# A change to a kernel

A Trainium2 kernel in Tile. Each change is traced through the code before it is run; then its result is given, and at the end why.

## The inputs

The reference program's inputs, by name, type and shape:

~~~text
x: float32 [8, 512, 256]
ctx_1024: float32 [8, 512, 256]
mask_1x1xSxS2_ik0: int32 [1, 1, 512, 512]
g_xattn: float32 [1]
g_ffn: float32 [1]
L0_xattn_wq: float32 [256, 256]
L0_xattn_bq: float32 [256]
L0_xattn_wk: float32 [256, 256]
L0_xattn_bk: float32 [256]
L0_xattn_wv: float32 [256, 256]
L0_xattn_bv: float32 [256]
L0_xattn_wo: float32 [256, 256]
L0_xattn_bo: float32 [256]
L0_ffn_router_w: float32 [256, 8]
L0_ffn_router_b: float32 [8]
L0_ffn_expert_up: float32 [8, 1024, 256]
L0_ffn_expert_down: float32 [8, 256, 1024]
~~~

## The kernel

This version passes the check below. Parts that the changes do not touch are left out, as marked.

~~~python
from collections import deque
from contextlib import ExitStack
# ... lines 3 to 8 stand in the diff
I32 = mybir.dt.int32
U32 = mybir.dt.uint32
BF16 = mybir.dt.bfloat16
AF = mybir.ActivationFunctionType
ALU = mybir.AluOpType
AX = mybir.AxisListType
PSUM = bass.MemoryType.PSUM
P = 128
B, S, D = 8, 512, 256
H, DH = 16, 16
E, FF = 8, 1024
DC = D // P
QT = S // P
FC = FF // P
EPS = 1e-5
NEG = -1e9
WINDOW = P
RSQRT_MAGIC = 1597463007.0
# ... lines 27 to 32 stand in the diff
def flamingo_layer(ctx: ExitStack, tc: tile.TileContext, a: dict, out: bass.AP):
    nc = tc.nc
    const = ctx.enter_context(tc.tile_pool(name="const", bufs=1))
# ... lines 36 to 54 stand in the diff
    bo = fixed([P, D], "bo")
    rw = fixed([P, DC, E], "rw")
    rb = fixed([P, E], "rb")
    gates = fixed([P, 2], "gates")
    tg = fixed([P, 2], "tg")
# ... lines 60 to 69 left out
    ident = fixed([P, P], "ident")
# ... lines 71 to 73 left out
    iota_i = fixed([P, E], "iota_i", I32)
    nc.gpsimd.iota(iota_i, pattern=[[1, E]], base=0, channel_multiplier=0)
    iota = fixed([P, E], "iota")
    nc.vector.tensor_copy(iota, iota_i)
    nc.scalar.activation(tg, gates, AF.Tanh)
    before = fixed([P, P], "before")
    nc.gpsimd.memset(before, 1.0)
    nc.gpsimd.affine_select(
        out=before, in_=before, pattern=[[1, P]], compare_op=ALU.is_gt, fill=0.0, base=0, channel_multiplier=-1
# ... lines 83 to 93 stand in the diff
    ident_v = ident.rearrange("p (g r i) -> p g r i", r=2, i=DH)
    for r in range(2):
        nc.vector.tensor_reduce(half[:, r : r + 1], ident_v[:, :, r, :], AX.XY, ALU.add)
    load_w("wqT")
    wkv = fixed([P, DC, 2 * D], "wkv")
    for i, n in enumerate(("wkT", "wvT")):
        nc.sync.dma_start(out=wkv[:, :, i * D : (i + 1) * D], in_=a[n].rearrange("(c p) d -> p c d", p=P))
        w[n] = wkv[:, :, i * D : (i + 1) * D]
    load_w("woT")
    own_i = fixed([P, 1], "own_i", I32)
# ... lines 104 to 110 stand in the diff
    act = fixed([P, S], "act")
    first = fixed([P, 1], "first")
# ... lines 113 to 119 stand in the diff
        nc.vector.memset(ones_b, 1.0)
        dropped = mk.tile([P, QT, S], BF16, tag="dropped", name="dropped")
        nc.vector.tensor_scalar(dropped, mask_i, 0.0, None, ALU.is_equal)
        n_ps = ps_mask.tile([P, S], F32, tag="n", name="n_ps")
        for t in range(QT):
            nc.tensor.matmul(n_ps, lhsT=ones_b, rhs=dropped[:, t, :], start=(t == 0), stop=(t == QT - 1))
        nc.vector.tensor_scalar(act, n_ps, float(S), None, ALU.is_lt)
# ... lines 127 to 150 left out
    def shared(p2, small, bank):
# ... lines 152 to 171 left out
        def normalized_T(b, which, dst, also=None):
            said = {}
            def stats():
                said["mv"], said["rstd"] = layernorm_scale(b, which)
                said["xn"] = p2.tile([P, QT, D], F32, tag="xn", name=f"xn_{which}_{b}", bufs=1)
            def scale(t):
                nc.vector.tensor_scalar(
                    said["xn"][:, t, :], xs[b][:, t, :],
                    said["mv"][:, t, 0:1], said["rstd"][:, t : t + 1], ALU.subtract, ALU.mult,
                )
            def turn(c):
                ps = bank(f"xnT_ps_{which}_{b}_{c}")
                for t in range(QT):
                    nc.tensor.transpose(ps[:, t * P : (t + 1) * P], said["xn"][:, t, c * P : (c + 1) * P], ident)
                nc.scalar.copy(dst[:, c, :], ps)
            return (
                [stats]
                + [lambda t=t: scale(t) for t in range(QT)]
                + ([lambda: also(said["xn"])] if also else [])
                + [lambda c=c: turn(c) for c in range(DC)]
            )
        def over_e(ap):
            return ap.unsqueeze(2).to_broadcast([P, QT, E])
        def over_t(ap):
            return ap.unsqueeze(1).to_broadcast([P, QT, E])
        def finish(b):
            x2T = p2.tile([P, DC, S], F32, tag="xnT", name=f"x2T{b}", bufs=1)
            said = {}
            def t3(name, dtype=F32):
                return small.tile([P, QT, E], dtype, tag=name, name=f"{name}{b}", bufs=2)
            def t2(name):
# ... lines 203 to 208 stand in the diff
                for t in range(QT):
                    for dc in range(DC):
                        nc.tensor.matmul(
                            ps[:, t * E : (t + 1) * E], lhsT=x2T[:, dc, t * P : (t + 1) * P], rhs=rw[:, dc, :],
                            start=(dc == 0), stop=(dc == DC - 1),
                        )
                lg = t3("lg")
                nc.vector.tensor_tensor(
                    lg, ps[:, : QT * E].rearrange("p (t e) -> p t e", e=E), over_t(rb), ALU.add
# ... lines 218 to 228 left out
                top = t3("top")
# ... lines 230 to 241 left out
                nc.vector.tensor_tensor(both, picks[0], picks[1], ALU.add)
                said["top"], said["picks"], said["both"] = top, picks, both
            def place():
                both = said["both"].rearrange("p t e -> p (t e)")
                ps = bank(f"place_ps{b}")
                n = QT * E
                nc.tensor.matmul(ps[:, :n], lhsT=before, rhs=both, start=True, stop=True)
                nc.tensor.matmul(ps[:, n : 2 * n], lhsT=ones, rhs=both, start=True, stop=True)
                place = t3("place")
# ... lines 251 to 273 stand in the diff
                said["raw"] = p2.tile([P, S], F32, tag="raw", name=f"raw_{b}_{c}_{r}")
                nc.scalar.copy(said["raw"], av)
            def turn():
                ps = bank(f"o_ps_{b}_{c}_{r}")
                for t in range(QT):
                    nc.tensor.transpose(ps[:, t * P : (t + 1) * P], said["raw"][:, t * P : (t + 1) * P], ident)
                parts = ps.rearrange("p (t j i) -> p t j i", t=QT, i=2 * DH)
                rinv = small.tile([P, QT, 4], F32, tag="rinv", name=f"rinv_{b}_{c}_{r}")
                nc.vector.reciprocal(rinv, parts[:, :, :, DH])
                nc.vector.tensor_tensor(
                    o.rearrange("p t (c j r) d -> p t c j r d", c=2, r=2)[:, :, c, :, r, :],
                    parts[:, :, :, :DH], rinv.unsqueeze(3).to_broadcast([P, QT, 4, DH]), ALU.mult,
                )
            return [fetch, turn]
        def project_out(b, t, o):
            said = {}
            def turn():
                row = o[:, t].rearrange("p h d -> p (h d)")
                ps = bank(f"oT_ps_{b}_{t}")
                for c in range(DC):
                    nc.tensor.transpose(ps[:, c * P : (c + 1) * P], row[:, c * P : (c + 1) * P], ident)
                oT = p2.tile([P, DC, P], F32, tag="oT", name=f"oT_{b}_{t}")
                nc.scalar.copy(oT.rearrange("p c q -> p (c q)"), ps[:, :D])
                said["oT"] = oT
            def add():
                ps = bank(f"proj_ps_{b}_{t}")
                for c in range(DC):
                    nc.tensor.matmul(
                        ps[:, :D], lhsT=said["oT"][:, c, :], rhs=w["woT"][:, c, :],
                        start=(c == 0), stop=(c == DC - 1),
                    )
                y = p2.tile([P, D], F32, tag="y", name=f"y_{b}_{t}")
                nc.vector.tensor_tensor(y, ps[:, :D], bo, ALU.add)
                nc.vector.scalar_tensor_tensor(
                    xs[b][:, t, :], y, tg[:, 0:1], xs[b][:, t, :], ALU.mult, ALU.add
# ... lines 309 to 314 stand in the diff
        small = pool("near_small", 4)
        hold = pool("near_hold", 1)
        ps_s = pool("near_ps_s", 4, space=PSUM)
        ps_g = pool("near_ps_g", 3, space=PSUM)
        ps_av = pool("near_ps_av", 1, space=PSUM)
# ... lines 320 to 325 stand in the diff
            window_i[0:1, 0:1], engines=(mybir.EngineType.SP,), min_val=0, max_val=S - WINDOW,
            skip_runtime_bounds_check_because="it is the lesser of the first key and S - WINDOW",
        )
        wins = {}
        def load_win(b):
            t = p2.tile([P, DC, WINDOW], F32, tag="win", name=f"win{b}", bufs=3)
            nc.sync.dma_start(
                out=t, in_=a["ctxT"][b].rearrange("(c p) s -> p c s", p=P)[:, :, bass.ds(at, WINDOW)]
            )
            wins[b] = t
        load_win(0)
        load_win(1)
        kept = held([P, 1], "kept")
        here = held([P, 1], "here")
        nc.vector.tensor_scalar(here, own, window, None, ALU.add)
        eq = held([P, S], "eq")
        nc.vector.tensor_scalar(eq, keys, here, None, ALU.is_equal)
        nc.vector.tensor_tensor_reduce(eq, eq, act, scale=1.0, scalar=0.0, op0=ALU.mult, op1=ALU.max, accum_out=kept)
        diag = held([P, P], "diag")
        nc.vector.tensor_scalar(diag, ident, kept, None, ALU.mult)
        row_ps = bank("row_ps")
        nc.tensor.matmul(row_ps[:, :P], lhsT=ones, rhs=diag, start=True, stop=True)
        lead = held([P, 1], "lead")
        nc.vector.tensor_tensor(lead, here, first, ALU.is_equal)
        drop = held([P, P], "drop")
        nc.vector.tensor_scalar(drop, row_ps[:, :P], -1.0, 1.0, ALU.mult, ALU.add)
        pick = held([P, P], "pick")
        nc.vector.scalar_tensor_tensor(pick, drop, lead, diag, ALU.mult, ALU.add)
        bvk = held([P, D], "bvk")
        nc.vector.tensor_scalar(bvk, bv, kept, None, ALU.mult)
        vals = [held([P, H, 2 * DH], f"nv{i}") for i in range(3)]
        for t in vals:
            nc.vector.memset(t[:, :, DH:], 1.0)
            nc.vector.tensor_scalar(t[:, :, DH:], t[:, :, DH:], kept, None, ALU.mult)
        less = held([P, 2], "less")
        ident_j = ident.rearrange("p (j i) -> p i j", i=2 * DH)
        for i in range(2):
            nc.vector.tensor_reduce(less[:, i : i + 1], ident_j[:, DH * i, :], AX.X, ALU.add)
        nc.vector.tensor_scalar(less, less, -1.0, None, ALU.mult)
        bks = held([P, 2, DC], "bks")
        for i in range(2):
# ... lines 367 to 376 stand in the diff
            q = p2.tile([P, DC, S], F32, tag="q", name=f"n_q{b}")
            k = p2.tile([P, DC, 2, WINDOW], F32, tag="k", name=f"n_k{b}")
            km = p2.tile([P, DC, 2, WINDOW], F32, tag="km", name=f"n_km{b}")
            v = vals[b % 3]
            made[b] = (q, k, km, v)
            said = {}
            def keys_values():
                ps = bank(f"kv_ps{b}")
                for dc in range(DC):
                    nc.tensor.matmul(
                        ps, lhsT=wins[b][:, dc, :], rhs=wkv[:, dc, :], start=(dc == 0), stop=(dc == DC - 1)
                    )
                said["kn"] = p2.tile([P, D], F32, tag="kn", name=f"kn{b}")
                nc.scalar.copy(said["kn"], ps[:, :D])
                nc.vector.scalar_tensor_tensor(
                    v[:, :, :DH], ps[:, D:].rearrange("p (h d) -> p h d", d=DH), kept,
                    bvk.rearrange("p (h d) -> p h d", d=DH), ALU.mult, ALU.add,
                )
            def keys_T():
                ps = bank(f"k_ps{b}")
                for c in range(DC):
                    nc.tensor.matmul(
                        ps[:, c * WINDOW : (c + 1) * WINDOW], lhsT=said["kn"][:, c * P : (c + 1) * P], rhs=pick,
# ... lines 400 to 407 left out
            def queries(c):
                ps = bank(f"q_ps{b}_{c}")
                for dc in range(DC):
                    nc.tensor.matmul(
                        ps, lhsT=w["wqT"][:, dc, c * P : (c + 1) * P], rhs=xnT[:, dc, :],
                        start=(dc == 0), stop=(dc == DC - 1),
                    )
                nc.scalar.activation(q[:, c, :], ps, AF.Identity, bias=bqs[:, c : c + 1], scale=1.0 / DH**0.5)
            return (
                [keys_values]
                + normalized_T(b, "a", xnT)
                + [keys_T]
                + [lambda c=c: queries(c) for c in range(DC)]
# ... lines 421 to 427 stand in the diff
                for j in range(4):
                    rows_j = slice(32 * j, 32 * j + 32)
                    nc.tensor.matmul(
                        ps[j][:, u], lhsT=q[rows_j, c, t * P : (t + 1) * P], rhs=k[rows_j, c], start=True, stop=True
                    )
            for j in range(4):
                nc.vector.tensor_reduce(
# ... lines 435 to 450 stand in the diff
            pT = p2.tile([P, 4, S], F32, tag="pT", name=f"n_pT{b}_{c}_{i}")
            ps = [ps_s.tile([P, S], F32, tag="s", name=f"w_ps{b}_{c}_{i}_{j}") for j in range(4)]
# ... lines 453 to 459 stand in the diff
            return pT
        def weigh(b, c, i, pT):
            av = ps_av.tile([P, S], F32, tag="av", name=f"n_av{b}_{c}_{i}")
            for j in range(4):
                nc.tensor.matmul(
                    av[32 * j : 32 * j + 32, :], lhsT=made[b][3][:, 8 * c + 2 * j + 1 - i, :], rhs=pT[:, j, :],
# ... lines 466 to 468 left out
        steps, queue = deque(), deque()
        outs = {}
        def weigh_and_divide(b, c, i, pT):
            av = weigh(b, c, i, pT)
            if (c, i) == (0, 0):
                outs[b] = p2.tile([P, QT, H, DH], F32, tag="o", name=f"n_o{b}", bufs=1)
            steps.extend(divide(b, c, 1 - i, av, outs[b]))
            if (c, i) == (1, 1):
# ... lines 477 to 482 stand in the diff
        behind = None
        for b in range(-1, B):
            if 0 <= b and b + 2 < B:
                load_x(b + 2)
                load_win(b + 2)
                queue.extend(prepare(b + 2))
            if b == -1:
                load_x(1)
            for g in range(4):
                c, i = g // 2, g % 2
                if b >= 0:
                    pT = weights_T(b, c, i)
                fill = -(-len(queue) // (4 - g))
                runs = []
                if behind is not None:
                    runs.append(lambda now=behind: weigh_and_divide(*now))
                if b + 1 < B:
# ... lines 500 to 504 left out
                behind = (b, c, i, pT) if b >= 0 else None
                per = -(-fill // max(len(runs), 1))
                for run in runs:
                    run()
                    while steps:
                        steps.popleft()()
# ... lines 511 to 518 stand in the diff
        p4 = pool("att4", 3)
        small = pool("small", 4)
        vpool = pool("values", 1)
        ps_s = pool("ps_s", 3, space=PSUM)
        ps_g = pool("ps_g", 3, space=PSUM)
        ps_av = pool("ps_av", 2, space=PSUM)
        def bank(name):
            return ps_g.tile([P, 512], F32, tag="g", name=name)
        layernorm_scale, normalized_T, finish, divide, project_out = shared(p2, small, bank)
        ctxs = {}
        def load_ctx(b):
            t = p2.tile([P, DC, S], F32, tag="ctxT", name=f"ctxT{b}")
            nc.sync.dma_start(out=t, in_=a["ctxT"][b].rearrange("(c p) s -> p c s", p=P))
            ctxs[b] = t
        vals = [vpool.tile([P, QT, H, 2 * DH], F32, tag=f"v{i}", name=f"v{i}") for i in range(2)]
# ... lines 534 to 539 stand in the diff
        some = vpool.tile([P, QT], F32, tag="some", name="some")
        nc.vector.tensor_reduce(some, negm, AX.X, ALU.max)
        nc.vector.tensor_scalar(some, some, NEG / 2, None, ALU.is_gt)
        some_ps = bank("some_ps")
        for t in range(QT):
            diag = small.tile([P, P], F32, tag="diag", name=f"diag{t}")
            nc.vector.tensor_scalar(diag, ident, some[:, t : t + 1], None, ALU.mult)
            nc.tensor.matmul(some_ps[:, t * P : (t + 1) * P], lhsT=ones, rhs=diag, start=True, stop=True)
# ... lines 548 to 591 left out
        def scores(b, h, t):
            q, kT, _ = qkv[b]
# ... lines 594 to 607 left out
        def turn_weights(b, h, t, pe, pT, on_vector):
# ... lines 609 to 611 left out
            src = ps.rearrange("p (k q) -> p k q", q=P)
            dst = pT[:, :, t * P : (t + 1) * P]
# ... lines 614 to 625 left out
        soon, steps = deque(), deque()
# ... lines 627 to 635 left out
        def third_stage():
# ... lines 637 to 641 left out
            if k == QT - 1 and h % 8 >= 6:
# ... lines 643 to 646 left out
                if (h // 8, h % 2) == GROUPS[-1]:
                    for t in range(QT):
                        steps.extend(project_out(b, t, o))
                    steps.extend(finish(b))
                    if b + 2 < B:
                        steps.extend(prepare(b + 2))
        for step in prepare(0):
            step()
        n = 0
        for b in range(B):
            if b + 1 < B:
                load_x(b + 1)
                load_ctx(b + 1)
            if b == 0:
                steps.extend(prepare(1))
            for c, r in GROUPS:
                for h in range(8 * c + r, 8 * c + 8, 2):
                    for t in range(QT):
                        scored.append((b, h, t, scores(b, h, t)))
                        if weighing:
# ... lines 667 to 679 left out
        while weighing:
            third_stage()
        while soon or steps:
            (soon or steps).popleft()()
    is_near = nc.values_load(
        near_i[0:1, 0:1], min_val=0, max_val=1, skip_runtime_bounds_check_because="it is a product of comparisons"
# ... lines 686 to 840 stand in the diff
    from concourse.bass_utils import run_bass_kernel_spmd
    def flat(name, *shape):
        return np.ascontiguousarray(inputs[name]).reshape(*shape)
    def turned(name, *axes):
        return np.ascontiguousarray(np.asarray(inputs[name]).transpose(*axes))
    given = {
        "x": flat("x", B * S, D),
        "ctxT": turned("ctx_1024", 0, 2, 1),
# ... lines 849 to 874 left out
~~~

## The check

Each version is built for the chip and then run in the instruction-level simulator with its race detector on. The run must end, and the outputs must be finite and agree with the reference within bounds. A version can fail by a data race, a semaphore race, a deadlock, NaN or inf, wrong values, a read of memory that it has not written, or a refusal by the build. The simulator fills memory that was never written with NaN and refuses most reads of bytes that still belong to an earlier tile. Tile gives a tile its slot at its first write; tiles of one tag take their slots in the order in which the code first writes them, while other ready work may be reordered; a deadlock over slots is found when the kernel is built.

## Change 1, to the kernel above

~~~diff
--- before.py
+++ after.py
@@ -3,6 +3,7 @@
 import concourse.bass as bass
 import concourse.tile as tile
 from concourse import mybir
+from concourse.ap import dram_disjoint_views
 from concourse.masks import make_identity
 from concourse._compat import with_exitstack
 F32 = mybir.dt.float32
@@ -27,6 +28,8 @@
 TOKENS = B * S
 GROUP = 2 * P
 SLOTS = (2 * TOKENS + E * (GROUP - 1)) // GROUP
+EARLY = B - 2
+EARLY_SLOTS = -(-(EARLY * S * 2 - E * (GROUP - 1)) // GROUP)
 TABLE = TOKENS // GROUP
 TABLES = (E - 1) * TABLE + SLOTS
 @with_exitstack
@@ -36,19 +39,27 @@
     keep = ctx.enter_context(tc.tile_pool(name="keep", bufs=1))
     def fixed(shape, name, dtype=F32):
         return const.tile(shape, dtype, tag=name, name=name)
-    xs = [keep.tile([P, QT, D], F32, tag=f"x{b}", name=f"x{b}") for b in range(B)]
+    xs = {}
     rows = tc.dram_tile([TOKENS, D], F32, name="rows")
     table = tc.dram_tile([TABLES * GROUP, 2], F32, name="table")
+    table_parts = dram_disjoint_views(table, B * QT * 2)
+    out_parts = dram_disjoint_views(out, 2)
     def token_rows(ap, b):
         return ap[b * S : (b + 1) * S, :].rearrange("(t p) d -> p t d", p=P)
     def load_x(b):
+        xs[b] = keep.tile([P, QT, D], F32, tag="x", name=f"x{b}", bufs=4)
         nc.sync.dma_start(out=xs[b], in_=token_rows(a["x"], b))
     load_x(0)
     w = {}
     for n in ("wqT", "woT"):
         w[n] = fixed([P, DC, D], n)
-    mask_i = fixed([P, QT, S], "mask_i", I32)
-    nc.sync.dma_start(out=mask_i, in_=a["mask"].rearrange("(t p) k -> p t k", p=P))
+    early = ExitStack()
+    mk = early.enter_context(tc.tile_pool(name="mask", bufs=1))
+    def load_mask(pool):
+        t = pool.tile([P, QT, S], I32, tag="mask_i", name="mask_i")
+        nc.sync.dma_start(out=t, in_=a["mask"].rearrange("(t p) k -> p t k", p=P))
+        return t
+    mask_i = load_mask(mk)
     bq = fixed([P, DC], "bq")
     bk = fixed([P, DC], "bk")
     bv = fixed([P, D], "bv")
@@ -83,11 +94,26 @@
     )
     tokens_i = fixed([P, B * QT], "tokens_i", I32)
     nc.gpsimd.iota(tokens_i, pattern=[[P, B * QT]], base=0, channel_multiplier=1)
-    tokens = fixed([P, B * QT], "tokens")
-    nc.vector.tensor_copy(tokens, tokens_i)
-    none = fixed([P, TABLES * GROUP // P, 2], "none")
+    entry = fixed([P, B * QT, 2, 2], "entry")
+    for i in range(2):
+        nc.gpsimd.tensor_copy(entry[:, :, i, 0], tokens_i)
+    place_i = fixed([P, B * QT, 2], "place_i", I32)
+    none = mk.tile([P, TABLES * GROUP // P, 2], F32, tag="none", name="none")
     nc.gpsimd.memset(none, float(TOKENS))
     nc.sync.dma_start(out=table.rearrange("(p n) c -> p n c", p=P), in_=none)
+    lower = fixed([P, E, E], "lower")
+    nc.gpsimd.memset(lower, 1.0)
+    nc.gpsimd.affine_select(
+        out=lower, in_=lower, pattern=[[1, E], [-1, E]], compare_op=ALU.is_gt, fill=0.0, base=0, channel_multiplier=0
+    )
+    full_i = fixed([P, TABLE], "full_i", I32)
+    nc.gpsimd.iota(full_i, pattern=[[GROUP, TABLE]], base=0, channel_multiplier=0)
+    full = fixed([P, TABLE], "full")
+    nc.gpsimd.tensor_copy(full, full_i)
+    slot_i = fixed([P, SLOTS], "slot_i", I32)
+    nc.gpsimd.iota(slot_i, pattern=[[1, SLOTS]], base=0, channel_multiplier=0)
+    slot = fixed([P, SLOTS], "slot")
+    nc.gpsimd.tensor_copy(slot, slot_i)
     filled = keep.tile([P, E], F32, tag="filled", name="filled")
     nc.vector.tensor_scalar(filled, iota, float(TOKENS), None, ALU.mult)
     half = fixed([P, 2], "half")
@@ -104,7 +130,7 @@
     nc.gpsimd.iota(own_i, pattern=[[0, 1]], base=0, channel_multiplier=1)
     own = fixed([P, 1], "own")
     nc.vector.tensor_copy(own, own_i)
-    keys_i = fixed([P, S], "keys_i", I32)
+    keys_i = mk.tile([P, S], I32, tag="keys_i", name="keys_i")
     nc.gpsimd.iota(keys_i, pattern=[[1, S]], base=0, channel_multiplier=0)
     keys = fixed([P, S], "keys")
     nc.vector.tensor_copy(keys, keys_i)
@@ -113,7 +139,7 @@
     window = fixed([P, 1], "window")
     window_i = fixed([P, 1], "window_i", I32)
     near_i = fixed([P, 1], "near_i", I32)
-    with tc.tile_pool(name="mask", bufs=1) as mk, tc.tile_pool(name="ps_mask", bufs=1, space=PSUM) as ps_mask:
+    with early, tc.tile_pool(name="ps_mask", bufs=1, space=PSUM) as ps_mask:
         def column(name, n=1):
             return mk.tile([P, n], F32, tag=name, name=name)
         ones_b = mk.tile([P, P], BF16, tag="ones_b", name="ones_b")
@@ -203,6 +229,7 @@
                 return small.tile([P, QT], F32, tag=name, name=f"{name}{b}", bufs=2)
             def keep_rows(xn):
                 nc.sync.dma_start(out=token_rows(rows, b), in_=xn)
+            def keep_x():
                 nc.sync.dma_start(out=token_rows(out, b), in_=xs[b])
             def route():
                 ps = bank(f"route_ps{b}")
@@ -251,23 +278,22 @@
                 for t in range(QT):
                     nc.vector.tensor_tensor(place[:, t, :], ps[:, t * E : (t + 1) * E], filled, ALU.add)
                     nc.vector.tensor_tensor(filled, ps[:, n + t * E : n + (t + 1) * E], filled, ALU.add)
-                entry = small.tile([P, QT, 2, 2], F32, tag="entry", name=f"entry{b}", bufs=2)
+                mine = slice(b * QT, (b + 1) * QT)
                 at = small.tile([P, QT, 2], F32, tag="at", name=f"at{b}", bufs=2)
-                at_i = small.tile([P, QT, 2], I32, tag="at_i", name=f"at_i{b}", bufs=2)
                 for i in range(2):
                     c = t3(f"at{i}")
                     nc.vector.tensor_tensor(c, said["picks"][i], place, ALU.mult)
                     nc.vector.tensor_reduce(at[:, :, i], c, AX.X, ALU.add)
-                    nc.vector.tensor_copy(entry[:, :, i, 0], tokens[:, b * QT : (b + 1) * QT])
-                    nc.vector.tensor_scalar(entry[:, :, i, 1], said["top"][:, :, i], tg[:, 1:2], None, ALU.mult)
-                nc.vector.tensor_copy(at_i, at)
-                for t in range(QT):
+                    nc.vector.tensor_scalar(entry[:, mine, i, 1], said["top"][:, :, i], tg[:, 1:2], None, ALU.mult)
+                nc.vector.tensor_copy(place_i[:, mine, :], at)
+                for t in range(b * QT, (b + 1) * QT):
                     for i in range(2):
                         nc.gpsimd.indirect_dma_start(
-                            out=table[:, :], out_offset=bass.IndirectOffsetOnAxis(ap=at_i[:, t, i : i + 1], axis=0),
+                            out=table_parts[2 * t + i][:, :],
+                            out_offset=bass.IndirectOffsetOnAxis(ap=place_i[:, t, i : i + 1], axis=0),
                             in_=entry[:, t, i, :], in_offset=None,
                         )
-            return normalized_T(b, "f", x2T, keep_rows) + [route, place]
+            return [keep_x] + normalized_T(b, "f", x2T, keep_rows) + [route, place]
         def divide(b, c, r, av, o):
             said = {}
             def fetch():
@@ -309,6 +335,167 @@
                 )
             return [turn, add]
         return layernorm_scale, normalized_T, finish, divide, project_out
+    def experts(pool, half_bank, bank):
+        plans = pool("plan", 1)
+        weights = pool("weights", 3)
+        gather = pool("gather", 3)
+        hpool = pool("hT", 2)
+        tables, loaded, fetched, turned, made = {}, {}, {}, {}, {}
+        def plan(k):
+            n = (EARLY_SLOTS, SLOTS - EARLY_SLOTS)[k]
+            said = {}
+            def planned(shape, name, dtype=F32):
+                return plans.tile(shape, dtype, tag=f"{name}{k}", name=f"{name}{k}")
+            def count():
+                count = planned([P, E], "count")
+                nc.vector.scalar_tensor_tensor(count, iota, -float(TOKENS), filled, ALU.mult, ALU.add)
+                if k == 0:
+                    nc.vector.tensor_scalar(count, count, 1.0 - GROUP, None, ALU.add)
+                more = planned([P, E, TABLE], "more")
+                nc.vector.tensor_tensor(
+                    more, count.unsqueeze(2).to_broadcast([P, E, TABLE]),
+                    full.unsqueeze(1).to_broadcast([P, E, TABLE]), ALU.is_gt,
+                )
+                groups = planned([P, E], "groups")
+                nc.vector.tensor_reduce(groups, more, AX.X, ALU.add)
+                if k == 1:
+                    nc.vector.tensor_tensor(groups, groups, tables["done"], ALU.subtract)
+                ahead = planned([P, E, E], "ahead")
+                nc.vector.tensor_tensor(ahead, lower, groups.unsqueeze(1).to_broadcast([P, E, E]), ALU.mult)
+                begin = planned([P, E], "begin")
+                nc.vector.tensor_reduce(begin, ahead, AX.X, ALU.add)
+                past = planned([P, n, E], "past")
+                nc.vector.tensor_tensor(
+                    past, slot[:, :n].unsqueeze(2).to_broadcast([P, n, E]), begin.unsqueeze(1).to_broadcast([P, n, E]),
+                    ALU.is_ge,
+                )
+                whose = planned([P, n], "whose")
+                nc.vector.tensor_reduce(whose, past, AX.X, ALU.add)
+                whose_i = planned([P, n], "whose_i", I32)
+                nc.vector.tensor_scalar(whose_i, whose, -1.0, None, ALU.add)
+                line = planned([P, E], "line")
+                nc.vector.scalar_tensor_tensor(line, iota, float(TABLE), begin, ALU.mult, ALU.subtract)
+                if k == 1:
+                    nc.vector.tensor_tensor(line, line, tables["done"], ALU.add)
+                mine = planned([P, E], "mine")
+                nc.vector.scalar_tensor_tensor(mine, begin, own, line, ALU.is_le, ALU.mult)
+                far = planned([P, 1], "far")
+                nc.vector.tensor_reduce(far, mine, AX.X, ALU.max)
+                line_i = planned([P, 1], "line_i", I32)
+                nc.vector.tensor_tensor(line_i, far, own, ALU.add)
+                said["line_i"], said["whose_i"] = line_i, whose_i
+                listed = gather.tile([n, GROUP, 2], F32, tag="listed", name=f"listed{k}", bufs=1)
+                nc.gpsimd.indirect_dma_start(
+                    out=listed.rearrange("s n c -> s (n c)"), out_offset=None,
+                    in_=table.rearrange("(r n) c -> r (n c)", n=GROUP),
+                    in_offset=bass.IndirectOffsetOnAxis(ap=line_i[:n, :], axis=0),
+                )
+                said["listed"] = listed
+                if k == 0:
+                    done = planned([P, E], "done")
+                    nc.vector.tensor_scalar(done, begin, -1.0, float(EARLY_SLOTS), ALU.mult, ALU.add)
+                    nc.vector.tensor_scalar(done, done, 0.0, None, ALU.max)
+                    nc.vector.tensor_tensor(done, done, groups, ALU.min)
+                    tables["done"] = done
+            def turn():
+                turned_ps = bank(f"turned_ps{k}")[:, : 4 * n].rearrange("p (i h s) -> p i h s", i=2, h=2)
+                for h in range(2):
+                    for i in range(2):
+                        nc.tensor.transpose(
+                            turned_ps[:, i, h, :], said["listed"][:, h * P : (h + 1) * P, i], ident[:n, :n]
+                        )
+                of = planned([P, 2, n], "of", I32)
+                nc.vector.tensor_scalar(of, turned_ps[:, 0], float(TOKENS - 1), None, ALU.min)
+                to = planned([P, 2, n], "to", I32)
+                nc.vector.tensor_copy(to, turned_ps[:, 0])
+                weight = planned([P, 2, n], "weight")
+                nc.vector.tensor_copy(weight, turned_ps[:, 1])
+                tables[k] = (said["whose_i"], of, to, weight)
+            return [count, turn]
+        def planned_for(s):
+            return (*tables[0], s) if s < EARLY_SLOTS else (*tables[1], s - EARLY_SLOTS)
+        def load(s):
+            whose_i, _, _, _, n = planned_for(s)
+            e = nc.values_load(
+                whose_i[0:1, n : n + 1], engines=(mybir.EngineType.SP,), min_val=0, max_val=E - 1,
+                skip_runtime_bounds_check_because="it counts the experts that begin at or before a group, less one",
+            )
+            up = weights.tile([P, DC, FF], F32, tag="up", name=f"up{s}")
+            down = weights.tile([P, FC, D], F32, tag="down", name=f"down{s}")
+            nc.sync.dma_start(out=up, in_=a["upT"][bass.ds(e, 1)].rearrange("o (c p) f -> p (o c) f", p=P))
+            nc.sync.dma_start(out=down, in_=a["downT"][bass.ds(e, 1)].rearrange("o (c p) d -> p (o c) d", p=P))
+            loaded[s] = (up, down)
+        def rows_of(src, s, h, dst):
+            _, of, _, _, n = planned_for(s)
+            nc.gpsimd.indirect_dma_start(
+                out=dst, out_offset=None, in_=src[:, :],
+                in_offset=bass.IndirectOffsetOnAxis(ap=of[:, h, n : n + 1], axis=0),
+            )
+        def fetch(s):
+            xg = gather.tile([P, 2, D], F32, tag="xg", name=f"xg{s}")
+            for h in range(2):
+                rows_of(rows, s, h, xg[:, h, :])
+            fetched[s] = xg
+        def turn(s):
+            xg = fetched.pop(s)
+            ps = bank(f"x_ps{s}").rearrange("p (c r) -> p c r", c=DC)
+            for dc in range(DC):
+                for h in range(2):
+                    nc.tensor.transpose(ps[:, dc, h * P : (h + 1) * P], xg[:, h, dc * P : (dc + 1) * P], ident)
+            xT = gather.tile([P, DC, GROUP], F32, tag="xT", name=f"xT{s}", bufs=2)
+            nc.vector.tensor_copy(xT, ps)
+            turned[s] = xT
+        def go_up(s, f):
+            up, xT = loaded[s][0], turned[s]
+            if f == 0:
+                made[s] = hpool.tile([P, FC, GROUP], F32, tag="hT", name=f"hT{s}")
+            ps = half_bank(f"h_ps{s}_{f}").rearrange("p (i r) -> p i r", i=2)
+            for i in range(2):
+                for dc in range(DC):
+                    nc.tensor.matmul(
+                        ps[:, i, :], lhsT=up[:, dc, (f + i) * P : (f + i + 1) * P], rhs=xT[:, dc, :],
+                        start=(dc == 0), stop=(dc == DC - 1),
+                    )
+            nc.scalar.activation(made[s][:, f : f + 2, :], ps, AF.Gelu)
+        said_y = {}
+        def go_down(s, h):
+            down, hT = loaded[s][1], made[s]
+            _, _, to, weight, n = planned_for(s)
+            if h == 0:
+                said_y[s] = gather.tile([P, 2, D], F32, tag="y", name=f"y{s}", bufs=2)
+                for i in range(2):
+                    rows_of(out, s, i, said_y[s][:, i, :])
+            y = said_y[s]
+            ps = bank(f"o_ps{s}_{h}")[:, :D]
+            for f in range(FC):
+                nc.tensor.matmul(
+                    ps, lhsT=hT[:, f, h * P : (h + 1) * P], rhs=down[:, f, :], start=(f == 0), stop=(f == FC - 1)
+                )
+            nc.vector.scalar_tensor_tensor(y[:, h, :], ps, weight[:, h, n : n + 1], y[:, h, :], ALU.mult, ALU.add)
+            nc.gpsimd.indirect_dma_start(
+                out=out_parts[h][:, :], out_offset=bass.IndirectOffsetOnAxis(ap=to[:, h, n : n + 1], axis=0),
+                in_=y[:, h, :], in_offset=None, bounds_check=TOKENS - 1, oob_is_err=False,
+            )
+        def start():
+            for s in range(2):
+                load(s)
+                fetch(s)
+        def compute():
+            for s in range(SLOTS):
+                if s + 2 < SLOTS:
+                    yield lambda s=s: fetch(s + 2)
+                for f in range(0, FC, 2):
+                    yield lambda s=s, f=f: go_up(s, f)
+                if s + 1 < SLOTS:
+                    yield lambda s=s: turn(s + 1)
+                if s > 0:
+                    for h in range(2):
+                        yield lambda s=s, h=h: go_down(s - 1, h)
+                if s + 2 < SLOTS:
+                    yield lambda s=s: load(s + 2)
+            for h in range(2):
+                yield lambda h=h: go_down(SLOTS - 1, h)
+        return plan(0) + [start, lambda: turn(0)], plan(1), compute()
     def attend_near(att):
         pool = lambda name, bufs, **kw: att.enter_context(tc.tile_pool(name=name, bufs=bufs, **kw))
         p2 = pool("near2", 2)
@@ -320,6 +507,9 @@
         def bank(name):
             return ps_g.tile([P, 512], F32, tag="g", name=name)
         layernorm_scale, normalized_T, finish, divide, project_out = shared(p2, small, bank)
+        first_plan, other_plan, compute = experts(
+            pool, lambda name: ps_s.tile([P, 512], F32, tag="s", name=name), bank
+        )
         def held(shape, name, dtype=F32):
             return hold.tile(shape, dtype, tag=name, name=name)
         at = nc.values_load(
@@ -367,10 +557,9 @@
             nc.vector.tensor_scalar(bks[:, i, :], bk, half[:, 1 - i : 2 - i], None, ALU.mult)
         bqs = held([P, DC], "bqs")
         nc.vector.tensor_scalar(bqs, bq, 1.0 / DH**0.5, None, ALU.mult)
-        tops = [[held([P, QT, 2 * (P + DH)], f"tops{i}{c}") for c in range(DC)] for i in range(2)]
-        for pair in tops:
-            for t in pair:
-                nc.gpsimd.memset(t, 0.0)
+        tops = [held([P, QT, 2 * (P + DH)], f"tops{c}") for c in range(DC)]
+        for t in tops:
+            nc.gpsimd.memset(t, 0.0)
         made = {}
         def prepare(b):
             xnT = p2.tile([P, DC, S], F32, tag="xnT", name=f"n_xnT{b}", bufs=1)
@@ -421,7 +610,7 @@
             )
         def find_tops(b, c, tp):
             q, k = made[b][:2]
-            top = tops[b % 2][c]
+            top = tops[c]
             ps = [ps_s.tile([P, 2, 2, WINDOW], F32, tag="s", name=f"t_ps{b}_{c}_{tp}_{j}") for j in range(4)]
             for u in range(2):
                 t = 2 * tp + u
@@ -435,16 +624,16 @@
                     top[:, 2 * tp : 2 * tp + 2, :].rearrange("p t (i x) -> p t i x", i=2)[:, :, :, 32 * j], ps[j],
                     AX.X, ALU.max,
                 )
-        lower = {}
+        lowered = {}
         def lower_tops(b, c, i):
             q = made[b][0]
-            if (c, i) == (0, 0):
-                lower[b] = p2.tile([P, DC, 2, S], F32, tag="ql", name=f"ql{b}")
+            if i == 0:
+                lowered[b, c] = p2.tile([P, 2, S], F32, tag="ql", name=f"ql{b}_{c}")
             ps = bank(f"top_ps{b}_{c}_{i}")
             for t in range(QT):
-                nc.tensor.transpose(ps[:, t * P : (t + 1) * P], tops[b % 2][c][:, t, P * i : P * i + P], ident)
+                nc.tensor.transpose(ps[:, t * P : (t + 1) * P], tops[c][:, t, P * i : P * i + P], ident)
             nc.vector.scalar_tensor_tensor(
-                lower[b][:, c, i, :], q[:, c, :], half[:, 1 - i : 2 - i], ps, ALU.mult, ALU.add
+                lowered[b, c][:, i, :], q[:, c, :], half[:, 1 - i : 2 - i], ps, ALU.mult, ALU.add
             )
         def weights_T(b, c, i):
             km = made[b][2]
@@ -453,7 +642,7 @@
             for j in range(4):
                 rows_j = slice(32 * j, 32 * j + 32)
                 nc.tensor.matmul(
-                    ps[j], lhsT=km[rows_j, c, i, :], rhs=lower[b][rows_j, c, i, :], start=True, stop=True
+                    ps[j], lhsT=km[rows_j, c, i, :], rhs=lowered[b, c][rows_j, i, :], start=True, stop=True
                 )
             for j in range(4):
                 nc.scalar.activation(pT[:, j, :], ps[j], AF.Exp)
@@ -477,6 +666,10 @@
                 for t in range(QT):
                     queue.extend(project_out(b, t, outs[b]))
                 queue.extend(finish(b))
+                if b == EARLY - 1:
+                    queue.extend(first_plan)
+                if b == B - 1:
+                    queue.extend(other_plan)
         for step in prepare(0):
             step()
         queue.extend(prepare(1))
@@ -511,8 +704,12 @@
                     for _ in range(min(per, len(queue))):
                         queue.popleft()()
         weigh_and_divide(*behind)
-        while steps or queue:
-            (steps or queue).popleft()()
+        while steps:
+            steps.popleft()()
+        for step in compute:
+            step()
+            if queue:
+                queue.popleft()()
     def attend_anywhere(att):
         pool = lambda name, bufs, **kw: att.enter_context(tc.tile_pool(name=name, bufs=bufs, **kw))
         p2 = pool("att2", 2)
@@ -534,6 +731,7 @@
         for t in vals:
             nc.gpsimd.memset(t[:, :, :, DH:], 1.0)
         load_ctx(0)
+        mask_i = load_mask(p2)
         negm = vpool.tile([P, QT, S], F32, tag="negm", name="negm")
         qscale = vpool.tile([P, 2, S], F32, tag="qscale", name="qscale")
         nc.vector.tensor_scalar(negm, mask_i, 0.0, NEG, ALU.is_equal, ALU.mult)
@@ -686,155 +884,19 @@
     )
     with tc.If(is_near == 1) as which, ExitStack() as att:
         attend_near(att)
-    with which.Else(), ExitStack() as att:
-        attend_anywhere(att)
-    with ExitStack() as exp:
-        pool = lambda name, bufs, **kw: exp.enter_context(tc.tile_pool(name=name, bufs=bufs, **kw))
-        plan = pool("plan", 1)
-        weights = pool("weights", 3)
-        gather = pool("gather", 3)
-        hpool = pool("hT", 2)
-        ps_h = pool("ps_h", 3, space=PSUM)
-        ps_o = pool("ps_o", 3, space=PSUM)
-        ps_x = pool("ps_x", 2, space=PSUM)
-        def planned(shape, name, dtype=F32):
-            return plan.tile(shape, dtype, tag=name, name=name)
-        count = planned([P, E], "count")
-        nc.vector.scalar_tensor_tensor(count, iota, -float(TOKENS), filled, ALU.mult, ALU.add)
-        steps_i = planned([P, TABLE], "steps_i", I32)
-        nc.gpsimd.iota(steps_i, pattern=[[GROUP, TABLE]], base=0, channel_multiplier=0)
-        full = planned([P, TABLE], "full")
-        nc.vector.tensor_copy(full, steps_i)
-        more = planned([P, E, TABLE], "more")
-        nc.vector.tensor_tensor(
-            more, count.unsqueeze(2).to_broadcast([P, E, TABLE]), full.unsqueeze(1).to_broadcast([P, E, TABLE]), ALU.is_gt
-        )
-        groups = planned([P, E], "groups")
-        nc.vector.tensor_reduce(groups, more, AX.X, ALU.add)
-        begin = planned([P, E], "begin")
-        nc.vector.memset(begin, 0.0)
-        for e in range(1, E):
-            nc.vector.tensor_tensor(begin[:, e : e + 1], begin[:, e - 1 : e], groups[:, e - 1 : e], ALU.add)
-        slot_i = planned([P, SLOTS], "slot_i", I32)
-        nc.gpsimd.iota(slot_i, pattern=[[1, SLOTS]], base=0, channel_multiplier=0)
-        slot = planned([P, SLOTS], "slot")
-        nc.vector.tensor_copy(slot, slot_i)
-        past = planned([P, SLOTS, E], "past")
-        nc.vector.tensor_tensor(
-            past, slot.unsqueeze(2).to_broadcast([P, SLOTS, E]), begin.unsqueeze(1).to_broadcast([P, SLOTS, E]), ALU.is_ge
-        )
-        whose = planned([P, SLOTS], "whose")
-        nc.vector.tensor_reduce(whose, past, AX.X, ALU.add)
-        whose_i = planned([P, SLOTS], "whose_i", I32)
-        nc.vector.tensor_scalar(whose_i, whose, -1.0, None, ALU.add)
-        mine = planned([P, E], "mine")
-        nc.vector.tensor_scalar(mine, begin, own, None, ALU.is_le)
-        nth = planned([P, 1], "nth")
-        nc.vector.tensor_reduce(nth, mine, AX.X, ALU.add)
-        nc.vector.tensor_tensor(mine, mine, begin, ALU.mult)
-        from_ = planned([P, 1], "from_")
-        nc.vector.tensor_reduce(from_, mine, AX.X, ALU.max)
-        line = planned([P, 1], "line")
-        nc.vector.tensor_tensor(line, own, from_, ALU.subtract)
-        nc.vector.scalar_tensor_tensor(line, nth, float(TABLE), line, ALU.mult, ALU.add)
-        line_i = planned([P, 1], "line_i", I32)
-        nc.vector.tensor_scalar(line_i, line, -float(TABLE), None, ALU.add)
-        listed = planned([SLOTS, GROUP, 2], "listed")
-        nc.gpsimd.indirect_dma_start(
-            out=listed.rearrange("s n c -> s (n c)"), out_offset=None,
-            in_=table.rearrange("(r n) c -> r (n c)", n=GROUP),
-            in_offset=bass.IndirectOffsetOnAxis(ap=line_i[:SLOTS, :], axis=0),
-        )
-        turned_ps = ps_x.tile([P, 2, 2, SLOTS], F32, tag="x", name="turned_ps")
-        for h in range(2):
-            for i in range(2):
-                nc.tensor.transpose(turned_ps[:, i, h, :], listed[:, h * P : (h + 1) * P, i], ident[:SLOTS, :SLOTS])
-        weight = planned([P, 2, SLOTS], "weight")
-        nc.vector.tensor_copy(weight, turned_ps[:, 1])
-        to = planned([P, 2, SLOTS], "to", I32)
-        nc.vector.tensor_copy(to, turned_ps[:, 0])
-        of = planned([P, 2, SLOTS], "of", I32)
-        nc.vector.tensor_scalar(of, turned_ps[:, 0], float(TOKENS - 1), None, ALU.min)
-        loaded, fetched = {}, {}
-        def load(s):
-            e = nc.values_load(
-                whose_i[0:1, s : s + 1], engines=(mybir.EngineType.SP,), min_val=0, max_val=E - 1,
-                skip_runtime_bounds_check_because="it counts the experts that begin at or before a group, less one",
-            )
-            up = weights.tile([P, DC, FF], F32, tag="up", name=f"up{s}")
-            down = weights.tile([P, FC, D], F32, tag="down", name=f"down{s}")
-            nc.sync.dma_start(out=up, in_=a["upT"][bass.ds(e, 1)].rearrange("o (c p) f -> p (o c) f", p=P))
-            nc.sync.dma_start(out=down, in_=a["downT"][bass.ds(e, 1)].rearrange("o (c p) d -> p (o c) d", p=P))
-            loaded[s] = (up, down)
-        def rows_of(src, s, h, dst):
-            nc.gpsimd.indirect_dma_start(
-                out=dst, out_offset=None, in_=src[:, :],
-                in_offset=bass.IndirectOffsetOnAxis(ap=of[:, h, s : s + 1], axis=0),
-            )
-        def fetch(s):
-            xg = gather.tile([P, 2, D], F32, tag="xg", name=f"xg{s}")
-            for h in range(2):
-                rows_of(rows, s, h, xg[:, h, :])
-            fetched[s] = xg
-        def turn(s):
-            xg = fetched.pop(s)
-            ps = ps_x.tile([P, DC, GROUP], F32, tag="x", name=f"x_ps{s}")
-            for dc in range(DC):
-                for h in range(2):
-                    nc.tensor.transpose(ps[:, dc, h * P : (h + 1) * P], xg[:, h, dc * P : (dc + 1) * P], ident)
-            xT = gather.tile([P, DC, GROUP], F32, tag="xT", name=f"xT{s}")
-            nc.vector.tensor_copy(xT, ps)
-            return xT
-        def go_up(s, xT):
-            up = loaded[s][0]
-            hT = hpool.tile([P, FC, GROUP], F32, tag="hT", name=f"hT{s}")
-            for f in range(0, FC, 2):
-                ps = ps_h.tile([P, 2, GROUP], F32, tag="h", name=f"h_ps{s}_{f}")
-                for i in range(2):
-                    for dc in range(DC):
-                        nc.tensor.matmul(
-                            ps[:, i, :], lhsT=up[:, dc, (f + i) * P : (f + i + 1) * P], rhs=xT[:, dc, :],
-                            start=(dc == 0), stop=(dc == DC - 1),
-                        )
-                nc.scalar.activation(hT[:, f : f + 2, :], ps, AF.Gelu)
-            return hT
-        def go_down(s, hT):
-            down = loaded.pop(s)[1]
-            y = gather.tile([P, 2, D], F32, tag="y", name=f"y{s}")
-            for h in range(2):
-                rows_of(out, s, h, y[:, h, :])
-            for h in range(2):
-                ps = ps_o.tile([P, D], F32, tag="o", name=f"o_ps{s}_{h}")
-                for f in range(FC):
-                    nc.tensor.matmul(
-                        ps, lhsT=hT[:, f, h * P : (h + 1) * P], rhs=down[:, f, :],
-                        start=(f == 0), stop=(f == FC - 1),
-                    )
-                nc.vector.scalar_tensor_tensor(
-                    y[:, h, :], ps, weight[:, h, s : s + 1], y[:, h, :], ALU.mult, ALU.add
-                )
-            for h in range(2):
-                nc.gpsimd.indirect_dma_start(
-                    out=out[:, :], out_offset=bass.IndirectOffsetOnAxis(ap=to[:, h, s : s + 1], axis=0),
-                    in_=y[:, h, :], in_offset=None, bounds_check=TOKENS - 1, oob_is_err=False,
-                )
-        for s in range(2):
-            load(s)
-            fetch(s)
-        xT = turn(0)
-        behind = None
-        for s in range(SLOTS):
-            if s + 2 < SLOTS:
-                fetch(s + 2)
-            hT = go_up(s, xT)
-            if s + 1 < SLOTS:
-                xT = turn(s + 1)
-            if behind is not None:
-                go_down(*behind)
-            if s + 2 < SLOTS:
-                load(s + 2)
-            behind = (s, hT)
-        go_down(*behind)
+    with which.Else():
+        with ExitStack() as att:
+            attend_anywhere(att)
+        with ExitStack() as exp:
+            pool = lambda name, bufs, **kw: exp.enter_context(tc.tile_pool(name=name, bufs=bufs, **kw))
+            ps_h, ps_g = pool("ps_h", 4, space=PSUM), pool("ps_e", 4, space=PSUM)
+            first_plan, other_plan, compute = experts(
+                pool,
+                lambda name: ps_h.tile([P, 512], F32, tag="h", name=name),
+                lambda name: ps_g.tile([P, 512], F32, tag="e", name=name),
+            )
+            for step in [*first_plan, *other_plan, *compute]:
+                step()
 def kernel(**inputs):
     import numpy as np
     import concourse.bacc as bacc
~~~

### Trace

1. Hunks in order.
   - The import, EARLY and EARLY_SLOTS are added.
   - `xs` becomes a dict. `load_x` now makes a tile of tag `x` with bufs=4, where there were eight fixed tiles.
   - `table_parts` has 64 views and `out_parts` has 2.
   - `mask_i`, `none` and `keys_i` move to the early-closed pool `mask`.
   - `entry`, `place_i`, `lower`, `full` and `slot` become constants.
   - `keep_x` is split from `keep_rows`, and `place` scatters from the constants.
   - `experts` is new, with two plans and a step generator. In the near branch it uses tags `s` and `g` of PSUM.
   - `tops` is halved, and `lowered` is keyed by (b, c).
   - `first_plan` is queued after b=5 and `other_plan` after b=7; `compute` is interleaved with the rest of the queue.
   - `attend_anywhere` reloads the mask, and the experts run inside each branch.

2. Constants. SLOTS = (8192 + 2040)//256 = 39. EARLY = 6. EARLY_SLOTS = ceil((6144 - 2040)/256) = ceil(16.03) = 17. TABLE = 16 and TABLES = 112 + 39 = 151. Plan 0 has n=17 and plan 1 has n=22; `4 * n` is 68 and 88 columns, inside a bank of 512.

3. Are the 17 early slots full groups? `count + 1 - GROUP > 256*j` holds for floor(count/256) values of j. The floors sum to at least 4104/256, so to at least 17. In the near branch early slots therefore hold only tokens placed by batches 0 to 5, and later scatters go to other table rows.

4. Does `far`, a maximum, pick the right line? In plan 1 the step of `line` from e to e+1 is 16 - total_e + done_{e+1}, which is not negative, so the last expert with `begin <= own` gives the maximum. The largest line is at most 112 + 17 + 21 = 150, inside 151 rows.

5. Can `out_parts` hide a real conflict? Slot s-1, half 1, and slot s, half 0, may name one token under two experts. `go_down(s, 0)` reads `out` through `src[:, :]` for both halves before its first scatter. That read follows both scatters of s-1, and the scatter of s follows the read through `y`. Within one slot the two halves hold different tokens of one expert. How the builder relates a view to its base is not printed.

6. Is `tables[1]` there in time? After the last attention step the queue holds 8 steps of `project_out`, 11 of `finish(7)` and 2 of `other_plan`. One is popped after each compute step, so plan 1 is complete at about compute step 21, within s=2. The first use is slot 17, at s=15. This order holds.

7. PSUM in the near branch is 4 + 3 + 1 = 8 banks, and 4 + 4 for the experts in the Else. `half_bank` takes [P, 512] of tag `s`, also one bank. `place_i` receives an integer cast from VectorE in SBUF, which is legal. The SBUF total cannot be formed from the printed lines.

8. Now tag `x`. Near-branch writes are x0 (before the If), x1 at b=-1, x2 at b=0, x3 at b=1, x4 at b=2. With 4 slots, x4 is the first that needs an earlier tile released. By the code of the branch alone, x0's last read is in `finish(0)`, queued at b=1, g=0 and drained by the end of b=1, so x0 looks free at b=2.

9. Is x0 read anywhere else? `load_x(0)` stands once, before the If. `attend_anywhere` calls `load_ctx(0)`, then `prepare(0)`, and its loop starts with `load_x(b + 1)`, that is x1. Its batch 0 therefore reads the same tile x0 through `xs[0]`, in the Else. The left-out lines there are unchanged, and the old kernel also loaded x0 only at the top. Tile x0 thus has readers in both branches, and a tile's release depends on all its accessors. The Else readers come after the whole If body, so x0 cannot be released while the If body is scheduled.

10. Could x4 take another slot? x0 is pinned, leaving slots for x1, x2, x3. The next to be freed is x1, after `finish(1)`. At b=2 the code runs `load_x(4)` and `queue.extend(prepare(4))`. Only then, at g=0, does `weigh_and_divide(1, 1, 1)` add `project_out(1)` and `finish(1)` behind prepare(4).

11. Can the scheduler move `finish(1)` ahead of prepare(4)? Both write `said["xn"]`, tag `xn`, bufs=1. Tiles of one tag are first written in code order, so `xn_a_4` precedes `xn_f_1`. The first write of `xn_a_4` is `scale`, which reads `xs[4]`, so it needs x4 loaded. x4 needs x1's slot. x1's release needs `scale` of `finish(1)`, which writes `xn_f_1`, which must come after `xn_a_4`. That is a cycle: x4 → x1 → xn_f_1 → xn_a_4 → x4.

12. Did the old code have it? There each batch had its own tag `x{b}`, so no load waited for a release, and readers in both branches were harmless. Fixed tiles such as `filled` and `entry`, accessed in both branches, still have one tile per tag and need no release.

13. Other rings opened inside a branch, for comparison. Weights, bufs=3: `load(s + 2)` follows `go_down(s - 1)`, so slot 3 reuses slot 0 after its last matmul. `hT`, bufs=2: `go_up(2)` follows `go_down(0)`. `tops` reuse gives only waits against earlier transposes. All their readers lie in one branch.

14. Weighing. The arithmetic of the plans and the DRAM order hold in the printed lines. The fault met first is the slot ring of tag `x`: x0, shared by If and Else, holds one of four slots through the near branch, and the remaining three cannot serve x4 because prepare(4) precedes finish(1) on the one `xn` slot. It does not depend on data or timing and would appear while the kernel is built. The reservation is that the builder's release of a tile read in two exclusive branches is seen only through its general rule. The forecast is a deadlock over slots.

Verdict before the run: it deadlocks (chance of passing: 30 in 100).

### Result

The version deadlocked.

~~~text
DeadlockException: Deadlock detected!
Tile x4_1236 (needed by I-1237, InstDMACopy from kernel.py::51) is waiting for a slot of tag 'x' of pool 'keep' (bufs=4); all of that tag's slots are held by x0_65, x1_347, x2_499, x3_768.
Tile n_o2_1357 (needed by I-1367, InstTensorTensor from kernel.py::309) is waiting for a slot of tag 'o' of pool 'near2' (bufs=1); all of that tag's slots are held by n_o1_889.
If the tiles on a line above must be live at the same time, raise bufs= for their tag or give some of them another tag.
  line 933, in kernel: with tile.TileContext(nc) as tc:
~~~

## Trying a fix

Steps 8 to 11 found it: x4_1236 waits behind x0_65, x1_347, x2_499 and x3_768, and n_o2_1357 behind n_o1_889, whose reader is the same late `project_out(1)`. The cure gives each branch its own x0; a fifth buffer would take 4 KiB more per partition.

~~~diff
--- before.py
+++ after.py
@@ -50,5 +50,4 @@
         xs[b] = keep.tile([P, QT, D], F32, tag="x", name=f"x{b}", bufs=4)
         nc.sync.dma_start(out=xs[b], in_=token_rows(a["x"], b))
-    load_x(0)
     w = {}
     for n in ("wqT", "woT"):
@@ -524,4 +523,5 @@
             )
             wins[b] = t
+        load_x(0)
         load_win(0)
         load_win(1)
@@ -731,4 +731,5 @@
         for t in vals:
             nc.gpsimd.memset(t[:, :, :, DH:], 1.0)
+        load_x(0)
         load_ctx(0)
         mask_i = load_mask(p2)
~~~

In the near branch x0's readers end with `finish(0)`, coded during b=1, so x4 takes its slot at b=2. Then x5 takes x1's slot at b=3, after `finish(1)`. The Else has its own ring and no more SBUF is used. Likely no left-out line before the If reads `xs[0]`. The remaining risk is a hidden fault in the interleaved expert steps or the DRAM views. Chance of passing: 66 in 100.

The patched version passed the check.

The run confirms that an x0 per branch frees the ring; the patched version was not run on a chip. The patch cures the fault. It gives up the load of x0 before the If. The forecast's "The Else has its own ring" is false: both branches use tag `x` of pool `keep`, with separate tiles in the same four slots. That no left-out line before the If reads `xs[0]` was a guess; the pass fits it.

## Why change 1 failed

The rule that decides the case is Tile's: a tile keeps its slot until all its accessors are done, and one written before an If and used inside it keeps it at least until the If ends; and tiles of one tag are first written in code order. An exclusive branch does not exempt its readers. Before the change, `tag=f"x{b}"` gave each batch a slot of its own, so no load waited for a release and readers in both branches did no harm.

On a chip. The build stops while the instructions are being ordered, so no program exists and nothing reaches a chip.

The trace in hindsight. The forecast was right, and steps 9 to 11 decided it. The counts 39, 17, 64, 11 and 21 recompute.

The trace missed the second blocked tile, n_o2. Step 8 did not show why the queue drains by the end of b=1; the printed `fill = -(-len(queue) // (4 - g))` gives it, since at g=3 it takes the whole queue. Step 9 did not name the readers of `xs[0]` in `attend_anywhere`; the printed calls of `project_out(b, t, o)` and `finish(b)` there read `xs[b]`.

The message settles the reservation in step 14, since x0 is listed as a holder while x4 waits. The build stopped before the DRAM doubt in step 5 could be tested. The patched version leaves those views unchanged and passed the check, which found no fault in them.

To carry over. When per-item tiles with separate tags become one ring of slots, list every reader of each tile, including those in the other branch of an If, and count the slots left without the tiles that cannot be released. Then check whether the reader that frees the next slot comes, in the order of first writes of some other tag, behind work that needs the new tile; here that tag was `xn`, with one slot.
